# A change to a kernel

A Trainium2 kernel in raw Bass. Each change is traced through the code before it is run; then its result is given, and at the end why.

## The inputs

The reference program's inputs, by name, type and shape:

~~~text
r_dense_features: float32 [512, 128]
ids: int32 [512, 26]
tbl_0: float32 [1000, 128]
tbl_1: float32 [12500, 128]
tbl_2: float32 [1000, 128]
tbl_3: float32 [12500, 128]
tbl_4: float32 [1000, 128]
tbl_5: float32 [1250, 128]
tbl_6: float32 [12500, 128]
tbl_7: float32 [12500, 128]
tbl_8: float32 [125000, 128]
tbl_9: float32 [12500, 128]
tbl_10: float32 [12500, 128]
tbl_11: float32 [12500, 128]
tbl_12: float32 [1250, 128]
tbl_13: float32 [1000, 128]
tbl_14: float32 [1250, 128]
tbl_15: float32 [12500, 128]
tbl_16: float32 [1000, 128]
tbl_17: float32 [1000, 128]
tbl_18: float32 [12500, 128]
tbl_19: float32 [1250, 128]
tbl_20: float32 [1000, 128]
tbl_21: float32 [1000, 128]
tbl_22: float32 [1000, 128]
tbl_23: float32 [1000, 128]
tbl_24: float32 [1000, 128]
tbl_25: float32 [1000, 128]
W_top1: float32 [607, 512]
b_top1: float32 [512]
W_top2: float32 [512, 256]
b_top2: float32 [256]
W_top3: float32 [256, 1]
~~~

## The kernel

This version passes the check below.

~~~python
from contextlib import ExitStack
import concourse.bass as bass
from concourse import mybir
B = 512
D = 128
VOCAB = [1000, 12500, 1000, 12500, 1000, 1250, 12500, 12500, 125000, 12500, 12500, 12500, 1250, 1000,
         1250, 12500, 1000, 1000, 12500, 1250, 1000, 1000, 1000, 1000, 1000, 1000]
NT = len(VOCAB)
F = NT + 1
P = 128
T = B // P
QS = 32
SLOTS = P // 4
H1, H2 = 512, 256
N1, N2 = H1 // P, H2 // P
WARM = 4, 6
HOT_FROM = [0, 0, 0, 0, 0, 0, 0, 2, 2, 2, 2]
HOT = len(HOT_FROM)
EARLY = HOT_FROM.count(0)
HOT_ROWS = min(VOCAB)
HR = 8
HP = HOT_ROWS // HR
HALVES = [slice(0, HR // 2), slice(HR // 2, HR)]
HA = HP // 16 * 16
STEPS = 3 * HR
RAWS = 3
LANDED = 32
SPREAD = [2, 4, 7, HOT]
HOT_TABLES = [i for i in range(NT) if VOCAB[i] == HOT_ROWS][:HOT]
TABLES = HOT_TABLES + [i for i in range(NT) if i not in HOT_TABLES]
FEATURES = [0] + [1 + i for i in TABLES]
FIRST_GATHERED = [sum(t >= start for start in HOT_FROM) for t in range(T)]
ROW0 = [sum(NT - FIRST_GATHERED[u] for u in range(t)) - FIRST_GATHERED[t] for t in range(T)]
ROWS = sum(NT - first for first in FIRST_GATHERED)
GROUPS = [[range(a, min(a + 4, NT)) for a in range(first, NT, 4)] for first in FIRST_GATHERED]
SHIFTS = (F - 1) // 2
ZROWS = F + SHIFTS
PAIRS = F * SHIFTS
PC = 3
KP = PAIRS // PC
PF = F // PC
GRAM_PARTS = 8
PART = SLOTS // GRAM_PARTS
WHOLE = [(0, F, 0), (F, ZROWS, 0)]
SECOND_END = 2 * PF + SHIFTS
PIECES = [(0, PF, 0), (PF + 1, F, PF + 1), (F, SECOND_END, 0), (SECOND_END, ZROWS, SECOND_END - F)]
PIECES_READ = [1, 3, 4]
KEEP_WARM = 4
AFTER_HOT = [[], [("group", 0, 0)], [("group", 0, 1)], [("dense",)], [("group", 0, 2)], [("group", 0, 3)], [("group", 0, 4)]]
ITEMS = []
for _i in range(EARLY):
    ITEMS += [("hot", _i)] + AFTER_HOT[_i]
ITEMS += [("group", 1, 0), ("group", 1, 1), ("group", 1, 2), ("hot", 7), ("group", 1, 3), ("group", 1, 4)]
ITEMS += [("hot", 8), ("group", 2, 0), ("group", 2, 1), ("hot", 9), ("hot", 10), ("group", 2, 2), ("group", 2, 3)]
ITEMS += [("group", 3, 0), ("group", 3, 1), ("group", 3, 2), ("group", 3, 3)]
BANKS, _turned = [], 0
for _item in ITEMS:
    BANKS.append((2 + _item[1] % 2 if _item[1] <= EARLY else 2) if _item[0] == "hot" else _turned % 2)
    _turned += _item[0] != "hot"
BY_VECTOR = [("group", 3, 1)]
EYE, B1 = 0, P
PACKED = B1 + N1
def by_vector(item):
    return item in BY_VECTOR
def hot_columns(i):
    return slice(HOT_FROM[i] * P, B)
def copies(n, vector):
    return sum(by_vector(x) == vector for x in ITEMS[: n + 1])
def hot_done(i):
    return ITEMS.index(("hot", i)) + 1
def zs_done(t, c):
    if t < T - 1:
        return len(WHOLE) * (t + 1)
    return len(WHOLE) * t + PIECES_READ[c]
def pair_rows():
    rows = []
    for f in range(F):
        for k in range(1, SHIFTS + 1):
            lo, hi = sorted((FEATURES[f], FEATURES[(f + k) % F]))
            rows.append(D + lo * F - lo * (lo + 1) // 2 + hi - lo - 1)
    return rows
def build(nc, dense, ids, hot_ids, hot_rows, tables, w1, w2, b2, w3, packed, out, ids_half):
    fp32, bf16, fp16, i32 = mybir.dt.float32, mybir.dt.bfloat16, mybir.dt.float16, mybir.dt.int32
    ALU = mybir.AluOpType
    ACT = mybir.ActivationFunctionType
    with ExitStack() as ctx:
        def sb(name, shape, dt=fp32):
            return ctx.enter_context(nc.sbuf_tensor(name, shape, dt))
        def pb(name, shape):
            return ctx.enter_context(nc.psum_tensor(name, shape, fp32))
        def sem(name):
            return ctx.enter_context(nc.semaphore(name))
        def top(x):
            return x.bitcast(bf16)[..., 1::2]
        idx = sb("idx", [P, T, NT], i32)
        dense_rows = sb("dense_rows", [P, T, D])
        rows = sb("rows", [P, ROWS, D])
        xt = sb("xt", [D, T, P, F])
        xd = sb("xd", [D, T, P])
        small = sb("small", [P, PACKED])
        eye = small[:, EYE : EYE + P]
        b1s = small[:, B1 : B1 + N1]
        hot_row = sb("hot_row", [HP, HR])
        ids_first = sb("ids_first", [1, 2 * B], i32)
        ids16_first = sb("ids16_first", [1, 2 * B], fp16)
        ones16 = sb("ones16", [1, P], fp16)
        ids_rows = sb("ids_rows", [HOT - 2, B], i32)
        ids16 = sb("ids16", [HOT - 2, B], fp16)
        idb = sb("idb", [P, HOT, B], fp16)
        raw = [sb(f"raw{i}", [HP, HR, D]) for i in range(RAWS)]
        rest = [sb(f"rest{i}", [HP, HR, D]) for i in range(2)]
        low = [sb(f"low{i}", [HP, HR, D], bf16) for i in range(2)]
        onehot = [sb(f"onehot{i}", [HP, HR, B], bf16) for i in range(2)]
        idle = sb("idle", [P, 512], bf16)
        zs = sb("zs", [P, ZROWS * QS])
        flat = sb("flat", [P, PAIRS])
        pairs = sb("pairs", [KP, PC, P])
        w1s = sb("w1s", [P, 2 + PC, H1])
        w1d = sb("w1d", [P, H1])
        w2s = sb("w2s", [P, N1, H2])
        ones = sb("ones", [1, P], bf16)
        b2s = sb("b2s", [1, H2])
        b2_rest = sb("b2_rest", [1, H2])
        b2_low = sb("b2_low", [1, H2], bf16)
        w3s = sb("w3s", [P, H2])
        h1 = sb("h1", [P, N1, P])
        weighted = sb("weighted", [P, H2])
        ysq = sb("ysq", [P, T, QS])
        yt = sb("yt", [P, T, QS])
        p_tr = [pb(f"p_tr{i}", [P, 512]) for i in range(2)]
        p_gram = pb("p_gram", [P, SLOTS * QS])
        p_pair = pb("p_pair", [P, 512])
        p_hot = pb("p_hot", [P, 512])
        p_h1 = pb("p_h1", [P, 512])
        p_h2 = pb("p_h2", [P, 512])
        p_items = p_tr + [p_hot, p_h1]
        p_last_pairs = [p_pair, p_tr[0], p_tr[1]]
        s_ids = sem("s_ids")
        s_hot_row = sem("s_hot_row")
        s_ids_first = sem("s_ids_first")
        s_ids16_first = sem("s_ids16_first")
        s_ids_rows = sem("s_ids_rows")
        s_ids16 = sem("s_ids16")
        s_ids_half = sem("s_ids_half")
        s_idb = [sem(f"s_idb{i}") for i in range(len(SPREAD) - 1)]
        s_bcast = sem("s_bcast")
        s_idb_first = sem("s_idb_first")
        s_idb_second = sem("s_idb_second")
        s_dense = sem("s_dense")
        s_small = sem("s_small")
        s_w1d_in = sem("s_w1d_in")
        s_w1p = sem("s_w1p")
        s_w2 = sem("s_w2")
        s_w3 = sem("s_w3")
        s_b2 = sem("s_b2")
        s_b2_rest = sem("s_b2_rest")
        s_b2_parts = sem("s_b2_parts")
        s_first_raw = [sem(f"s_first_raw{h}") for h in range(2)]
        s_raw = [sem(f"s_raw{i}") for i in range(RAWS)]
        s_rows = [[sem(f"s_rows{t}_{g}") for g in range(len(GROUPS[t]))] for t in range(T)]
        s_idle = sem("s_idle")
        s_ones = sem("s_ones")
        s_clear = sem("s_clear")
        s_w1d = sem("s_w1d")
        s_rest = sem("s_rest")
        s_low = sem("s_low")
        s_onehot = sem("s_onehot")
        s_tr = sem("s_tr")
        s_act = sem("s_act")
        s_dve = sem("s_dve")
        s_gram = sem("s_gram")
        s_zs = sem("s_zs")
        s_flat = sem("s_flat")
        s_pt = sem("s_pt")
        s_pairs = sem("s_pairs")
        s_pairs_dve = sem("s_pairs_dve")
        s_l1 = sem("s_l1")
        s_h1 = sem("s_h1")
        s_h1_dve = sem("s_h1_dve")
        s_l2 = sem("s_l2")
        s_sum = sem("s_sum")
        s_y = sem("s_y")
        s_out = sem("s_out")
        block = ctx.enter_context(nc.Block())
        def raw_landed(i):
            return s_raw[i % RAWS], LANDED * (i // RAWS + (i % RAWS != 0))
        @block.sync
        def _(sp):
            def load_hot(i):
                table = tables[HOT_TABLES[i]].rearrange("(p k) d -> p k d", k=HR)
                for part in (slice(0, HA), slice(HA, HP)):
                    sp.dma_start(raw[i % RAWS][part, :, :], table[part, :, :]).then_inc(s_raw[i % RAWS], 16)
            def spread_ids(n):
                a, b = SPREAD[n : n + 2]
                rows_of = bass.AP(ids_half.tensor, ids_half.offset + (a - 2) * B, [[0, P], [B, b - a], [1, B]])
                sp.dma_start(idb[:, a:b, :], rows_of).then_inc(s_idb[n], 16)
            sp.dma_start(idx[:, :, :], ids.rearrange("(t p) f -> p t f", p=P)).then_inc(s_ids, 16)
            first = tables[HOT_TABLES[0]].rearrange("(p k) d -> p k d", k=HR)
            for h, half in enumerate(HALVES):
                for part in (slice(0, HA), slice(HA, HP)):
                    sp.dma_start(raw[0][part, half, :], first[part, half, :]).then_inc(s_first_raw[h], 16)
            sp.wait_ge(s_ids16, 1)
            sp.dma_start(ids_half, ids16[:, :]).then_inc(s_ids_half, 16)
            load_hot(1)
            sp.wait_ge(s_ids_half, 16)
            spread_ids(0)
            load_hot(2)
            sp.dma_start(dense_rows[:, :, :], dense.rearrange("(t p) d -> p t d", p=P)).then_inc(s_dense, 16)
            spread_ids(1)
            w1_pairs = w1[2 * D :, :].rearrange("(c p) n -> p c n", p=KP)
            w2_rows = w2.rearrange("(k p) n -> p k n", p=P)
            for i in range(RAWS, HOT):
                sp.wait_ge(s_tr, hot_done(i - RAWS))
                load_hot(i)
                if i == RAWS:
                    sp.dma_start(w1s[:, 0:2, :], w1[0 : 2 * D, :].rearrange("(k p) n -> p k n", p=D)).then_inc(s_w1d_in, 16)
                    spread_ids(2)
                elif i <= RAWS + PC:
                    c = i - RAWS - 1
                    sp.dma_start(w1s[0:KP, 2 + c, :], w1_pairs[:, c, :]).then_inc(s_w1p, 16)
                elif i == RAWS + PC + 1:
                    sp.dma_start(w2s[:, :, :], w2_rows).then_inc(s_w2, 16)
            for t in range(T):
                sp.wait_ge(s_y, t + 1)
                sp.dma_start(out[t * P : (t + 1) * P, :].rearrange("(q s) o -> q (s o)", s=QS), yt[0:P:QS, t, :]).then_inc(s_out, 16)
            sp.wait_ge(s_out, 16 * T)
        @block.gpsimd
        def _(pool):
            pool.wait_ge(s_ids, 16)
            for t in range(T):
                for g, group in enumerate(GROUPS[t]):
                    for j in group:
                        pool.indirect_dma_start(
                            rows[:, ROW0[t] + j, :], None, tables[TABLES[j]],
                            bass.IndirectOffsetOnAxis(ap=idx[:, t, j : j + 1], axis=0),
                        ).then_inc(s_rows[t][g], 16)
        def copy_out(copy, n):
            kind, *which = ITEMS[n]
            bank = p_items[BANKS[n]]
            if kind == "group":
                t, g = which
                size, f = len(GROUPS[t][g]), 1 + GROUPS[t][g][0]
                dst = xt[:, t, :, f : f + size].rearrange("d b f -> d f b")
                return copy(dst, bank[:, 0 : size * P].rearrange("d (f b) -> d f b", f=size))
            f, t0 = (1 + which[0], HOT_FROM[which[0]]) if which else (0, 0)
            return copy(xt[:, t0:, :, f], bank[:, t0 * P :].rearrange("d (t b) -> d t b", b=P))
        @block.scalar
        def _(act):
            act.dma_start(ids_first[:, :], hot_ids[0:2, :].rearrange("(o a) b -> o (a b)", o=1)).then_inc(s_ids_first, 16)
            act.dma_start(hot_row[:, :], hot_rows).then_inc(s_hot_row, 16)
            act.dma_start(ids_rows[:, :], hot_ids[2:, :]).then_inc(s_ids_rows, 16)
            act.dma_start(small[:, :], packed).then_inc(s_small, 16)
            act.dma_start(b2s[:, :], b2).then_inc(s_b2, 16)
            act.dma_start(w3s[:, :], w3.to_broadcast([P, H2])).then_inc(s_w3, 16)
            act.wait_ge(s_bcast, 2)
            nc.scalar.copy(idb[0:HP, 1, :], p_tr[1][0:HP, :]).then_inc(s_idb_second, 1)
            def copy_here(*item):
                n = ITEMS.index(item)
                act.wait_ge(s_tr, n + 1)
                if item == ("dense",):
                    nc.scalar.copy(xd[:, :, :], p_items[BANKS[n]][:, :].rearrange("d (t b) -> d t b", b=P))
                copy_out(nc.scalar.copy, n).then_inc(s_act, 1)
            def pick(t, c, end):
                z = zs[:, :]
                shift = 1 if t == T - 1 and c == 0 else QS
                z = bass.AP(z.tensor, z.offset + shift + c * PF * (QS + 1), [z.ap[0], [QS + 1, (end - c) * PF], [shift, SHIFTS]])
                act.wait_ge(s_zs, zs_done(t, end - 1))
                if t:
                    act.wait_ge(s_pt, t)
                once = flat[:, c * KP : end * KP].rearrange("p (f k) -> p f k", k=SHIFTS)
                nc.scalar.copy(once, z).then_inc(s_flat, 1)
            def pairs_out(t):
                act.wait_ge(s_pt, t + 1)
                if t:
                    act.wait_ge(s_l1, t)
                for a, b in ((0, 1), (1, PC)):
                    turned = p_pair[0:KP, a * P : b * P].rearrange("p (c b) -> p c b", b=P)
                    nc.scalar.copy(pairs[:, a:b, :], turned).then_inc(s_pairs, 1)
            def relu(t, outputs):
                act.wait_ge(s_l1, t + 1)
                if t:
                    act.wait_ge(s_l2, t)
                for n in outputs:
                    nc.scalar.activation(h1[:, n, :], p_h1[:, n * P : (n + 1) * P], ACT.Relu,
                                         bias=b1s[:, n : n + 1]).then_inc(s_h1, 1)
            for i in range(EARLY):
                copy_here("hot", i)
                for item in AFTER_HOT[i]:
                    copy_here(*item)
            act.wait_ge(s_small, 16)
            copy_here("group", 1, 0)
            copy_here("group", 1, 1)
            copy_here("group", 1, 2)
            copy_here("hot", 7)
            pick(0, 0, PC)
            pairs_out(0)
            copy_here("group", 1, 3)
            copy_here("group", 1, 4)
            relu(0, range(N1))
            copy_here("hot", 8)
            copy_here("group", 2, 0)
            copy_here("group", 2, 1)
            copy_here("hot", 9)
            pick(1, 0, PC)
            copy_here("hot", 10)
            pairs_out(1)
            copy_here("group", 2, 2)
            copy_here("group", 2, 3)
            relu(1, range(N1))
            copy_here("group", 3, 0)
            pick(2, 0, PC)
            pairs_out(2)
            relu(2, range(N1))
            copy_here("group", 3, 2)
            copy_here("group", 3, 3)
            def last_pairs_out(c):
                act.wait_ge(s_pt, T + c)
                nc.scalar.copy(pairs[:, c, :], p_last_pairs[c][0:KP, 0:P]).then_inc(s_pairs, 1)
            pick(T - 1, 0, 1)
            act.wait_ge(s_l1, T - 1)
            last_pairs_out(0)
            pick(T - 1, 1, 2)
            pick(T - 1, 2, 3)
            last_pairs_out(2)
            relu(T - 1, range(N1 // 2))
        @block.vector
        def _(dve):
            nc.vector.memset(idle[:, :], 0.0).then_inc(s_idle, 1)
            nc.vector.memset(ones16[:, :], 1.0)
            dve.wait_ge(s_ids_first, 16)
            nc.vector.tensor_copy(ids16_first[:, :], ids_first[:, :]).then_inc(s_ids16_first, 1)
            dve.wait_ge(s_ids_rows, 16)
            nc.vector.tensor_copy(ids16[:, :], ids_rows[:, :]).then_inc(s_ids16, 1)
            nc.vector.memset(ones[:, :], 1.0).then_inc(s_ones, 1)
            nc.vector.memset(ysq[:, :, :], 0.0)
            dve.wait_ge(s_bcast, 1)
            nc.vector.tensor_copy(idb[0:HP, 0, :], p_tr[0][0:HP, :]).then_inc(s_idb_first, 1)
            dve.wait_ge(s_hot_row, 16)
            def compare(i):
                if i == 0:
                    dve.wait_ge(s_idb_first, 1)
                elif i == 1:
                    dve.wait_ge(s_idb_second, 1)
                else:
                    dve.wait_ge(s_idb[sum(i >= start for start in SPREAD) - 1], 16)
                if i >= 2:
                    dve.wait_ge(s_tr, hot_done(i - 2))
                cols = hot_columns(i)
                for k in range(HR):
                    nc.vector.tensor_scalar(onehot[i % 2][:, k, cols], idb[0:HP, i, cols], hot_row[:, k : k + 1], None,
                                            ALU.is_equal).then_inc(s_onehot, 1)
            def split(i):
                if i:
                    dve.wait_ge(*raw_landed(i))
                for h, half in enumerate(HALVES):
                    if i == 0:
                        dve.wait_ge(s_first_raw[h], LANDED)
                    words = raw[i % RAWS][:, half, :]
                    nc.vector.tensor_sub(rest[i % 2][:, half, :], words, top(words)).then_inc(s_rest, 1)
                for h, half in enumerate(HALVES):
                    dve.wait_ge(s_rest, 2 * i + h + 1)
                    words = rest[i % 2][:, half, :]
                    nc.vector.tensor_sub(low[i % 2][:, half, :], words, top(words)).then_inc(s_low, 1)
            def turn_gram(t):
                z = zs[:, :].rearrange("p (g f) -> p g f", f=QS)
                gram = p_gram[:, :].rearrange("p (s g) -> p g s", g=QS)
                dve.wait_ge(s_gram, t + 1)
                if t:
                    dve.wait_ge(s_flat, t)
                for a, b, g in WHOLE if t < T - 1 else PIECES:
                    nc.vector.transpose(z[:, a:b, :], gram[:, g : g + b - a, :]).then_inc(s_zs, 1)
            def copy_here(*item):
                n = ITEMS.index(item)
                dve.wait_ge(s_tr, n + 1)
                copy_out(nc.vector.tensor_copy, n).then_inc(s_dve, 1)
            def results_out(t):
                if t == 0:
                    dve.wait_ge(s_w3, 16)
                dve.wait_ge(s_l2, t + 1)
                nc.vector.scalar_tensor_tensor(weighted[:, :], p_h2[:, 0:H2], 0.0, w3s[:, :], ALU.max, ALU.mult,
                                               accum_out=ysq[:, t, 0:1]).then_inc(s_sum, 1)
                dve.wait_ge(s_sum, t + 1)
                nc.vector.transpose(yt[:, t, :], ysq[:, t, :]).then_inc(s_y, 1)
            for i in range(EARLY + 2):
                if i == 3:
                    dve.wait_ge(s_b2, 16)
                    nc.vector.tensor_sub(b2_rest[:, :], b2s[:, :], top(b2s[:, :])).then_inc(s_b2_rest, 1)
                    dve.wait_ge(s_b2_rest, 1)
                    nc.vector.tensor_sub(b2_low[:, :], b2_rest[:, :], top(b2_rest[:, :])).then_inc(s_b2_parts, 1)
                if i == 4:
                    nc.vector.memset(p_gram[:, :], 0.0).then_inc(s_clear, 1)
                if i == 6:
                    dve.wait_ge(s_w1d_in, 16)
                    nc.vector.tensor_add(w1d[:, :], w1s[:, 0, :], w1s[:, 1, :]).then_inc(s_w1d, 1)
                compare(i)
                split(i)
            turn_gram(0)
            compare(9)
            split(9)
            compare(10)
            split(10)
            results_out(0)
            turn_gram(1)
            results_out(1)
            turn_gram(2)
            copy_here("group", 3, 1)
            results_out(2)
            turn_gram(3)
            dve.wait_ge(s_pt, T + 1)
            dve.wait_ge(s_l1, T - 1)
            nc.vector.tensor_copy(pairs[:, 1, :], p_last_pairs[1][0:KP, 0:P]).then_inc(s_pairs_dve, 1)
            dve.wait_ge(s_l1, T + 1)
            dve.wait_ge(s_l2, T - 1)
            for n in range(N1 // 2, N1):
                nc.vector.tensor_scalar(h1[:, n, :], p_hot[:, (n - 2) * P : (n - 1) * P], b1s[:, n : n + 1], 0.0,
                                        ALU.add, ALU.max).then_inc(s_h1_dve, 1)
            results_out(T - 1)
        @block.tensor
        def _(pe):
            order = []
            def through(last, *item):
                order.append(item)
                assert ITEMS[len(order) - 1] == item
                last.then_inc(s_tr, 1)
            def bank_free(n):
                if BANKS[n] in BANKS[:n]:
                    last = max(m for m in range(n) if BANKS[m] == BANKS[n])
                    vector = by_vector(ITEMS[last])
                    pe.wait_ge(s_dve if vector else s_act, copies(last, vector))
            def features_copied(t):
                n = max(n for n, x in enumerate(ITEMS) if x[0] == "group" and x[1] == t or x[0] == "hot" and HOT_FROM[x[1]] <= t)
                pe.wait_ge(s_act, copies(n, False))
                if copies(n, True):
                    pe.wait_ge(s_dve, copies(n, True))
            def select(i, a=0, b=STEPS):
                n = ITEMS.index(("hot", i))
                cols = hot_columns(i)
                if a == 0:
                    bank_free(n)
                    if i:
                        pe.wait_ge(*raw_landed(i))
                for step in range(a, b):
                    j, k = divmod(step, HR)
                    h = k // (HR // 2)
                    if j == 0 and i < EARLY:
                        pe.wait_ge(s_onehot, HR * i + k + 1)
                    elif step == 0:
                        pe.wait_ge(s_onehot, HR * (i + 1))
                    if k % (HR // 2) == 0:
                        if j == 0 and i == 0:
                            pe.wait_ge(s_first_raw[h], LANDED)
                        elif j == 1:
                            pe.wait_ge(s_rest, 2 * i + h + 1)
                        elif j == 2:
                            pe.wait_ge(s_low, 2 * i + h + 1)
                    part = top(raw[i % RAWS][:, k, :]) if j == 0 else top(rest[i % 2][:, k, :]) if j == 1 else low[i % 2][:, k, :]
                    last = nc.tensor.matmul(p_items[BANKS[n]][:, cols], part, onehot[i % 2][:, k, cols],
                                            start=step == 0, stop=step == STEPS - 1)
                if b == STEPS:
                    through(last, "hot", i)
            def turn_dense():
                n = ITEMS.index(("dense",))
                bank_free(n)
                pe.wait_ge(s_dense, 16)
                for t in range(T):
                    last = nc.tensor.transpose(p_items[BANKS[n]][:, t * P : (t + 1) * P], dense_rows[:, t, :], eye)
                through(last, "dense")
            def turn_group(t, g):
                n = ITEMS.index(("group", t, g))
                if (t, g) == (0, 0):
                    pe.wait_ge(s_idb_first, 1)
                elif (t, g) == (0, 1):
                    pe.wait_ge(s_idb_second, 1)
                bank_free(n)
                pe.wait_ge(s_rows[t][g], 16 * len(GROUPS[t][g]))
                for m, j in enumerate(GROUPS[t][g]):
                    last = nc.tensor.transpose(p_items[BANKS[n]][:, m * P : (m + 1) * P], rows[:, ROW0[t] + j, :], eye)
                through(last, "group", t, g)
            def gram(t, part):
                if part == 0:
                    features_copied(t)
                    if t:
                        pe.wait_ge(s_zs, zs_done(t - 1, PC - 1))
                    else:
                        pe.wait_ge(s_clear, 1)
                for s in range(part * PART, (part + 1) * PART):
                    for q in range(4):
                        x = xt[:, t, q * SLOTS + s, :]
                        last = nc.tensor.matmul(p_gram[q * QS : q * QS + F, s * QS : s * QS + F], x, x, start=True, stop=True)
                if part == GRAM_PARTS - 1:
                    last.then_inc(s_gram, 1)
            def layer1_bank(t, n):
                if t == T - 1 and n >= N1 // 2:
                    return p_hot[:, (n - 2) * P : (n - 1) * P]
                return p_h1[:, n * P : (n + 1) * P]
            def layer1_dense(t, outputs=range(N1)):
                for n in outputs:
                    if n == 0:
                        if t:
                            pe.wait_ge(s_h1, N1 * t)
                        else:
                            pe.wait_ge(s_w1d, 1)
                            pe.wait_ge(s_act, copies(ITEMS.index(("hot", EARLY)), False))
                    nc.tensor.matmul(layer1_bank(t, n), w1d[:, n * P : (n + 1) * P], xd[:, t, :],
                                     start=n == 0 or t == T - 1 and n == N1 // 2, stop=False, skip_group_check=True)
            def turn_pairs(t, c, bank):
                pe.wait_ge(s_flat, t + (c + 1 if t == T - 1 else 1))
                return nc.tensor.transpose(bank, flat[:, c * KP : (c + 1) * KP], eye)
            def turn_all_pairs(t):
                if t:
                    pe.wait_ge(s_pairs, 2 * t)
                for c in range(PC):
                    last = turn_pairs(t, c, p_pair[0:KP, c * P : (c + 1) * P])
                last.then_inc(s_pt, 1)
            def layer1(t, n, c):
                return nc.tensor.matmul(layer1_bank(t, n), w1s[0:KP, 2 + c, n * P : (n + 1) * P], pairs[:, c, :],
                                        start=False, stop=c == PC - 1, skip_group_check=True)
            def layer1_first(t):
                if t == 0:
                    pe.wait_ge(s_w1p, 16 * PC)
                pe.wait_ge(s_pairs, 2 * t + 1)
                for n in range(N1):
                    layer1(t, n, 0)
            def layer1_others(t):
                pe.wait_ge(s_pairs, 2 * t + 2)
                for n in range(N1):
                    for c in range(1, PC):
                        last = layer1(t, n, c)
                last.then_inc(s_l1, 1)
            def layer2_bias(t):
                if t == 0:
                    pe.wait_ge(s_w2, 16)
                    pe.wait_ge(s_b2_parts, 1)
                    pe.wait_ge(s_ones, 1)
                else:
                    pe.wait_ge(s_y, t)
                for n, part in enumerate((top(b2s[:, :]), top(b2_rest[:, :]), b2_low[:, :])):
                    nc.tensor.matmul(p_h2[:, 0:H2], ones[:, :], part, start=n == 0, stop=False)
            def layer2(t, k):
                if t == T - 1 and k >= N1 // 2:
                    pe.wait_ge(s_h1_dve, k - 1)
                else:
                    pe.wait_ge(s_h1, N1 * t + k + 1)
                last = nc.tensor.matmul(p_h2[:, 0:H2], h1[:, k, :], w2s[:, k, :], start=False, stop=k == N1 - 1)
                if k == N1 - 1:
                    last.then_inc(s_l2, 1)
            def keep_warm(bank, count):
                for _ in range(count):
                    nc.tensor.matmul(bank[:, :], idle[:, 0:P], idle[:, :], start=True, stop=True)
            pe.wait_ge(s_idle, 1)
            keep_warm(p_h1, WARM[0])
            pe.wait_ge(s_ids16_first, 1)
            for n in range(2):
                nc.tensor.matmul(p_tr[n][0:HP, :], ones16[:, 0:HP], ids16_first[:, n * B : (n + 1) * B],
                                 start=True, stop=True).then_inc(s_bcast, 1)
            keep_warm(p_h1, WARM[1])
            for i in range(EARLY):
                select(i)
                if i == 0:
                    pe.wait_ge(s_small, 16)
                for kind, *which in AFTER_HOT[i]:
                    if kind == "dense":
                        turn_dense()
                    else:
                        turn_group(*which)
            select(7, 0, HR)
            for part in range(GRAM_PARTS):
                gram(0, part)
                select(7, HR + 2 * part, HR + 2 * part + 2)
                if part in (1, 3, 5):
                    turn_group(1, part // 2)
            select(8, 0, 2 * HR)
            layer1_dense(0)
            turn_all_pairs(0)
            turn_group(1, 3)
            layer1_first(0)
            turn_group(1, 4)
            layer1_others(0)
            gram(1, 0)
            select(8, 2 * HR, 2 * HR + 4)
            gram(1, 1)
            select(8, 2 * HR + 4)
            gram(1, 2)
            layer2_bias(0)
            layer2(0, 0)
            turn_group(2, 0)
            gram(1, 3)
            layer2(0, 1)
            select(9, 0, 4)
            gram(1, 4)
            layer2(0, 2)
            select(9, 4, 8)
            gram(1, 5)
            layer2(0, 3)
            select(9, 8, 12)
            turn_group(2, 1)
            gram(1, 6)
            select(9, 12, 18)
            gram(1, 7)
            select(9, 18)
            layer1_dense(1)
            select(10)
            turn_all_pairs(1)
            turn_group(2, 2)
            layer1_first(1)
            turn_group(2, 3)
            layer1_others(1)
            layer2_bias(1)
            layer2(1, 0)
            for part in range(GRAM_PARTS):
                gram(2, part)
                if part < N1 - 1:
                    layer2(1, part + 1)
                elif part < 2 * N1 - 1:
                    layer1_dense(2, [part - N1 + 1])
                if part == 5:
                    turn_group(3, 0)
            turn_group(3, 1)
            turn_all_pairs(2)
            layer1_first(2)
            layer1_others(2)
            layer2_bias(2)
            for k in range(N1):
                layer2(2, k)
            turn_group(3, 2)
            turn_group(3, 3)
            for part in range(GRAM_PARTS):
                gram(T - 1, part)
                if part < N1:
                    layer1_dense(T - 1, [part])
            layer2_bias(T - 1)
            keep_warm(p_tr[1], KEEP_WARM)
            pe.wait_ge(s_pairs, 2 * (T - 1))
            turn_pairs(T - 1, 0, p_last_pairs[0][0:KP, 0:P]).then_inc(s_pt, 1)
            pe.wait_ge(s_pairs, 2 * T - 1)
            layer1(T - 1, 0, 0)
            turn_pairs(T - 1, 1, p_last_pairs[1][0:KP, 0:P]).then_inc(s_pt, 1)
            layer1(T - 1, 1, 0)
            turn_pairs(T - 1, 2, p_last_pairs[2][0:KP, 0:P]).then_inc(s_pt, 1)
            layer1(T - 1, 2, 0)
            layer1(T - 1, 3, 0)
            pe.wait_ge(s_pairs_dve, 1)
            for n in range(N1):
                layer1(T - 1, n, 1)
            pe.wait_ge(s_pairs, 2 * T)
            for n in range(N1):
                last = layer1(T - 1, n, 2)
                if n % 2:
                    last.then_inc(s_l1, 1)
            for k in range(N1):
                layer2(T - 1, k)
def kernel(**inputs):
    import numpy as np
    import concourse.bacc as bacc
    from concourse.bass_utils import run_bass_kernel_spmd as run
    nc = bacc.Bacc("TRN2", target_bir_lowering=False, num_devices=1)
    arrays = {}
    def given(name, a):
        a = np.ascontiguousarray(a)
        arrays[name] = a
        return nc.dram_tensor(name, a.shape, mybir.dt.from_np(a.dtype), kind="ExternalInput").ap()
    w1 = np.asarray(inputs["W_top1"])
    order = list(range(D)) + list(range(w1.shape[0] - D, w1.shape[0])) + pair_rows()
    rows = np.arange(HOT_ROWS, dtype=np.float32).reshape(HP, HR)
    packed = np.concatenate([np.eye(P, dtype=np.float32), np.asarray(inputs["b_top1"]).reshape(N1, P).T], axis=1)
    args = [
        given("dense", inputs["r_dense_features"]),
        given("ids_", np.asarray(inputs["ids"])[:, TABLES]),
        given("hot_ids", np.asarray(inputs["ids"])[:, HOT_TABLES].T),
        given("hot_rows", rows),
        [given(f"table{i}", inputs[f"tbl_{i}"]) for i in range(NT)],
        given("w1", w1[order]),
        given("w2", inputs["W_top2"]),
        given("b2", np.asarray(inputs["b_top2"]).reshape(1, H2)),
        given("w3", np.asarray(inputs["W_top3"]).reshape(1, H2)),
        given("packed", packed),
        nc.dram_tensor("out", (B, 1), mybir.dt.float32, kind="ExternalOutput").ap(),
        nc.dram_tensor("ids_half", (HOT - 2, B), mybir.dt.float16).ap(),
    ]
    build(nc, *args)
    return run(nc, [arrays], core_ids=[0]).results[0]["out"]
~~~

## The check

Each version is built for the chip and then run in the instruction-level simulator with its race detector on. The run must end, and the outputs must be finite and agree with the reference within bounds. A version can fail by a data race, a semaphore race, a deadlock, NaN or inf, wrong values, a read of memory that it has not written, or a refusal by the build. The simulator fills memory that was never written with NaN and refuses most reads of bytes that still belong to an earlier tile.

## Change 1, to the kernel above

~~~diff
--- before.py
+++ after.py
@@ -14,7 +14,7 @@
 H1, H2 = 512, 256
 N1, N2 = H1 // P, H2 // P
 WARM = 4, 6
-HOT_FROM = [0, 0, 0, 0, 0, 0, 0, 2, 2, 2, 2]
+HOT_FROM = [0, 0, 0, 0, 0, 0, 0, 2, 2]
 HOT = len(HOT_FROM)
 EARLY = HOT_FROM.count(0)
 HOT_ROWS = min(VOCAB)
@@ -45,19 +45,18 @@
 SECOND_END = 2 * PF + SHIFTS
 PIECES = [(0, PF, 0), (PF + 1, F, PF + 1), (F, SECOND_END, 0), (SECOND_END, ZROWS, SECOND_END - F)]
 PIECES_READ = [1, 3, 4]
-KEEP_WARM = 4
+KEEP_WARM = 6
 AFTER_HOT = [[], [("group", 0, 0)], [("group", 0, 1)], [("dense",)], [("group", 0, 2)], [("group", 0, 3)], [("group", 0, 4)]]
 ITEMS = []
 for _i in range(EARLY):
     ITEMS += [("hot", _i)] + AFTER_HOT[_i]
 ITEMS += [("group", 1, 0), ("group", 1, 1), ("group", 1, 2), ("hot", 7), ("group", 1, 3), ("group", 1, 4)]
-ITEMS += [("hot", 8), ("group", 2, 0), ("group", 2, 1), ("hot", 9), ("hot", 10), ("group", 2, 2), ("group", 2, 3)]
-ITEMS += [("group", 3, 0), ("group", 3, 1), ("group", 3, 2), ("group", 3, 3)]
+ITEMS += [("hot", 8)] + [("group", 2, g) for g in range(5)] + [("group", 3, g) for g in range(5)]
 BANKS, _turned = [], 0
 for _item in ITEMS:
     BANKS.append((2 + _item[1] % 2 if _item[1] <= EARLY else 2) if _item[0] == "hot" else _turned % 2)
     _turned += _item[0] != "hot"
-BY_VECTOR = [("group", 3, 1)]
+BY_VECTOR = [("group", 3, 1), ("group", 3, 3)]
 EYE, B1 = 0, P
 PACKED = B1 + N1
 def by_vector(item):
@@ -300,19 +299,18 @@
             copy_here("hot", 8)
             copy_here("group", 2, 0)
             copy_here("group", 2, 1)
-            copy_here("hot", 9)
             pick(1, 0, PC)
-            copy_here("hot", 10)
             pairs_out(1)
             copy_here("group", 2, 2)
             copy_here("group", 2, 3)
+            copy_here("group", 2, 4)
             relu(1, range(N1))
             copy_here("group", 3, 0)
             pick(2, 0, PC)
             pairs_out(2)
+            copy_here("group", 3, 2)
             relu(2, range(N1))
-            copy_here("group", 3, 2)
-            copy_here("group", 3, 3)
+            copy_here("group", 3, 4)
             def last_pairs_out(c):
                 act.wait_ge(s_pt, T + c)
                 nc.scalar.copy(pairs[:, c, :], p_last_pairs[c][0:KP, 0:P]).then_inc(s_pairs, 1)
@@ -339,12 +337,8 @@
             def compare(i):
                 if i == 0:
                     dve.wait_ge(s_idb_first, 1)
-                elif i == 1:
+                else:
                     dve.wait_ge(s_idb_second, 1)
-                else:
-                    dve.wait_ge(s_idb[sum(i >= start for start in SPREAD) - 1], 16)
-                if i >= 2:
-                    dve.wait_ge(s_tr, hot_done(i - 2))
                 cols = hot_columns(i)
                 for k in range(HR):
                     nc.vector.tensor_scalar(onehot[i % 2][:, k, cols], idb[0:HP, i, cols], hot_row[:, k : k + 1], None,
@@ -361,6 +355,23 @@
                     dve.wait_ge(s_rest, 2 * i + h + 1)
                     words = rest[i % 2][:, half, :]
                     nc.vector.tensor_sub(low[i % 2][:, half, :], words, top(words)).then_inc(s_low, 1)
+            def mixed(i):
+                parts = raw[i % RAWS], rest[i % 2], low[i % 2]
+                dve.wait_ge(s_idb[sum(i >= start for start in SPREAD) - 1], 16)
+                dve.wait_ge(s_tr, hot_done(i - 2))
+                cols = hot_columns(i)
+                for n in range(4):
+                    for k in (2 * n, 2 * n + 1):
+                        nc.vector.tensor_scalar(onehot[i % 2][:, k, cols], idb[0:HP, i, cols], hot_row[:, k : k + 1], None,
+                                                ALU.is_equal).then_inc(s_onehot, 1)
+                    level, h = divmod(n, 2)
+                    if n == 0:
+                        dve.wait_ge(*raw_landed(i))
+                    if level:
+                        dve.wait_ge(s_rest, 2 * i + h + 1)
+                    words = parts[level][:, HALVES[h], :]
+                    nc.vector.tensor_sub(parts[level + 1][:, HALVES[h], :], words, top(words)).then_inc(
+                        s_low if level else s_rest, 1)
             def turn_gram(t):
                 z = zs[:, :].rearrange("p (g f) -> p g f", f=QS)
                 gram = p_gram[:, :].rearrange("p (s g) -> p g s", g=QS)
@@ -381,30 +392,29 @@
                                                accum_out=ysq[:, t, 0:1]).then_inc(s_sum, 1)
                 dve.wait_ge(s_sum, t + 1)
                 nc.vector.transpose(yt[:, t, :], ysq[:, t, :]).then_inc(s_y, 1)
-            for i in range(EARLY + 2):
-                if i == 3:
-                    dve.wait_ge(s_b2, 16)
-                    nc.vector.tensor_sub(b2_rest[:, :], b2s[:, :], top(b2s[:, :])).then_inc(s_b2_rest, 1)
-                    dve.wait_ge(s_b2_rest, 1)
-                    nc.vector.tensor_sub(b2_low[:, :], b2_rest[:, :], top(b2_rest[:, :])).then_inc(s_b2_parts, 1)
+            for i in range(HOT):
                 if i == 4:
                     nc.vector.memset(p_gram[:, :], 0.0).then_inc(s_clear, 1)
                 if i == 6:
                     dve.wait_ge(s_w1d_in, 16)
                     nc.vector.tensor_add(w1d[:, :], w1s[:, 0, :], w1s[:, 1, :]).then_inc(s_w1d, 1)
-                compare(i)
-                split(i)
+                if i < 2:
+                    compare(i)
+                    split(i)
+                else:
+                    mixed(i)
+            dve.wait_ge(s_b2, 16)
+            nc.vector.tensor_sub(b2_rest[:, :], b2s[:, :], top(b2s[:, :])).then_inc(s_b2_rest, 1)
+            dve.wait_ge(s_b2_rest, 1)
+            nc.vector.tensor_sub(b2_low[:, :], b2_rest[:, :], top(b2_rest[:, :])).then_inc(s_b2_parts, 1)
             turn_gram(0)
-            compare(9)
-            split(9)
-            compare(10)
-            split(10)
             results_out(0)
             turn_gram(1)
             results_out(1)
             turn_gram(2)
             copy_here("group", 3, 1)
             results_out(2)
+            copy_here("group", 3, 3)
             turn_gram(3)
             dve.wait_ge(s_pt, T + 1)
             dve.wait_ge(s_l1, T - 1)
@@ -569,8 +579,8 @@
                 select(7, HR + 2 * part, HR + 2 * part + 2)
                 if part in (1, 3, 5):
                     turn_group(1, part // 2)
+            layer1_dense(0)
             select(8, 0, 2 * HR)
-            layer1_dense(0)
             turn_all_pairs(0)
             turn_group(1, 3)
             layer1_first(0)
@@ -580,31 +590,22 @@
             select(8, 2 * HR, 2 * HR + 4)
             gram(1, 1)
             select(8, 2 * HR + 4)
-            gram(1, 2)
             layer2_bias(0)
-            layer2(0, 0)
-            turn_group(2, 0)
-            gram(1, 3)
-            layer2(0, 1)
-            select(9, 0, 4)
-            gram(1, 4)
-            layer2(0, 2)
-            select(9, 4, 8)
-            gram(1, 5)
-            layer2(0, 3)
-            select(9, 8, 12)
+            for part in range(2, GRAM_PARTS):
+                gram(1, part)
+                if part < 2 + N1:
+                    layer2(0, part - 2)
+                if part == 5:
+                    turn_group(2, 0)
             turn_group(2, 1)
-            gram(1, 6)
-            select(9, 12, 18)
-            gram(1, 7)
-            select(9, 18)
             layer1_dense(1)
-            select(10)
+            keep_warm(p_hot, KEEP_WARM)
             turn_all_pairs(1)
             turn_group(2, 2)
             layer1_first(1)
             turn_group(2, 3)
             layer1_others(1)
+            turn_group(2, 4)
             layer2_bias(1)
             layer2(1, 0)
             for part in range(GRAM_PARTS):
@@ -616,20 +617,22 @@
                 if part == 5:
                     turn_group(3, 0)
             turn_group(3, 1)
+            keep_warm(p_hot, KEEP_WARM)
             turn_all_pairs(2)
+            turn_group(3, 2)
             layer1_first(2)
             layer1_others(2)
             layer2_bias(2)
             for k in range(N1):
                 layer2(2, k)
-            turn_group(3, 2)
             turn_group(3, 3)
+            layer1_dense(T - 1)
+            layer2_bias(T - 1)
+            turn_group(3, 4)
+            keep_warm(p_pair, KEEP_WARM)
             for part in range(GRAM_PARTS):
                 gram(T - 1, part)
-                if part < N1:
-                    layer1_dense(T - 1, [part])
-            layer2_bias(T - 1)
-            keep_warm(p_tr[1], KEEP_WARM)
+            keep_warm(p_tr[1], 3)
             pe.wait_ge(s_pairs, 2 * (T - 1))
             turn_pairs(T - 1, 0, p_last_pairs[0][0:KP, 0:P]).then_inc(s_pt, 1)
             pe.wait_ge(s_pairs, 2 * T - 1)
~~~

### Trace

1. The diff, in order.
- `HOT_FROM` drops to 9 entries, so `HOT`, `SPREAD`, `FIRST_GATHERED`, `ROWS`, `GROUPS` and the shapes of `idb`, `ids16`, `ids_half` change.
- `KEEP_WARM` goes 4 to 6; `ITEMS`, hence `BANKS`, is rewritten; `BY_VECTOR` gains `("group", 3, 3)`.
- Scalar queue: hot 9 and 10 go; `("group", 2, 4)`, `("group", 3, 4)` come; (3, 2) moves before `relu(2)`; (3, 3) leaves.
- Vector queue: `compare` serves only 0 and 1; `mixed(i)` replaces compare and split for 2..8; the `b2` split moves after the loop; `copy_here("group", 3, 3)` is added.
- Tensor queue: `layer1_dense(0)` moves before `select(8)`; gram(1) is re-interleaved; `keep_warm(p_hot, ...)` appears twice, `keep_warm(p_pair, ...)` once; the tail is reordered.

2. Shapes. `SPREAD` is [2, 4, 7, 9], three `s_idb` semaphores. `FIRST_GATHERED` = [7, 7, 9, 9]; groups per tile 5 each: tile 2 has 9-12, 13-16, 17-20, 21-24, 25. `ROWS` = 19+19+17+17 = 72, was 68: `rows` grows by 2048 bytes a partition. `idb` loses 2·512·2 = 2048 bytes. `ids_half` has 7 rows; `spread_ids(2)` reads rows 5..6. The space does not grow.

3. Loads on sync. `range(3, 9)`: i = 3 brings w1d and `spread_ids(2)`, 4..6 bring `s_w1p` (48), 7 brings `s_w2`. All of `s_w1p` and `s_w2` are still issued, so no wait on them starves.

4. Does the tensor order match `ITEMS`, which `through` asserts? Indices: hot6 11, g04 12, g10 13, g11 14, g12 15, hot7 16, g13 17, g14 18, hot8 19, g20..g24 20..24, g30..g34 25..29. On the tensor queue: g10, g11, g12 at gram(0) parts 1, 3, 5, hot7 at part 7, g13, g14, hot8 at `select(8, 2 * HR + 4)`, g20 at part 5, g21, g22, g23, g24, g30, g31, g32, g33, g34. It matches.

5. `mixed(i)`, i = 2: it waits `s_idb[0]` ≥ 16 and `hot_done(0)` = 1. n = 0: onehot k 0, 1, raw wait, rest half 0 (`s_rest` 5). n = 1: k 2, 3, rest half 1 (6). n = 2: k 4, 5, wait `s_rest` ≥ 5, low half 0. n = 3: k 6, 7, wait 6, low half 1. Totals per i remain 8, 2, 2. `select` waits `s_onehot` ≥ 8i+k+1, `s_rest` ≥ 2i+h+1, `s_low` ≥ 2i+h+1, so every operand is waited for under its own semaphore. At i = 8: `s_idb[2]` and `hot_done(6)` = 12, met by the early loop; raw 2 third landing, 32·(2+1) = 96. Overwriting onehot, rest and low of i-2 follows that item's last matmul. It holds.

6. `b2` split moved: `layer2_bias(0)` waits `s_b2_parts`; the split precedes `turn_gram(0)` and depends only on loads. No cycle there.

7. `layer1_dense(0)` earlier: bank `p_h1` held hot7 (bank 2+7%2 = 3). It waits `s_act` ≥ copies(16) = 17 and `s_w1d`; the scalar queue copies hot7 before `pick(0, ...)`. hot8 sits in bank 2, `p_hot`, whose previous item hot6 is waited by `bank_free`. Closed.

8. `results_out(0)` before `turn_gram(1)`: it waits `s_l2` ≥ 1, signalled at gram(1) part 5. That needs `relu(0)`, which needs `s_l1` ≥ 1, all before gram(1, 0). gram(1) needs only `s_zs` ≥ 2 from `turn_gram(0)`. No cycle.

9. First `keep_warm(p_hot, KEEP_WARM)`, after `layer1_dense(1)`. It writes all 512 columns of `p_hot`. The last contents are hot8, columns 256..511, read by `copy_here("hot", 8)` on the scalar queue, which raises `s_act` to 20. Which tensor wait before the keep-warm requires 20?
- gram(1, 0): `features_copied(1)`; the highest item is g14 (hot8 starts at tile 2), copies(18) = 19; `s_zs` ≥ 2.
- `layer2_bias(0)`: `s_w2`, `s_b2_parts`, `s_ones`.
- `layer2(0, k)`: `s_h1` ≥ 1..4, from `relu(0)`, which the scalar queue runs before the hot8 copy.
- g20: the turned counter is 11, bank 1; previous item g13, copies(17) = 18; plus rows.
- g21: counter 12, bank 0; previous g14, copies(18) = 19; plus rows.
- `layer1_dense(1)`: `s_h1` ≥ 4, `relu(0)` again.
- `keep_warm` has no wait.
None reaches 20. The first that does is g22, bank 1, previous g20, 21, and it comes after the keep-warm.

10. Could another path order it? The `s_rows` increments come from gather DMAs waiting only on `s_ids`; `s_w2` follows `hot_done(4)`. The vector signals waited for, `s_zs` from `turn_gram(0)` and `s_b2_parts`, precede the hot8 copy. So the scalar read of `p_hot` and the six matmuls into it are unordered. The removed `select(9)` carried `bank_free`, which waited for the hot8 copy; that wait went with it. The gap in time is large (gram parts 2..7), yet nothing enforces it. The Trainium skill's PSUM page says TensorE writing a bank while ScalarE reads it raises a collision, and asks for a semaphore guard by bank.

11. The other keep-warms. Second `p_hot`: g22 and later waited past `s_act` 20, so the copy is done. `p_pair` before gram(3): `layer1_others(2)` waited `s_pairs` ≥ 6. `p_tr[1]` at the end: `features_copied(3)` waits all scalar copies and `s_dve` ≥ 2. These close.

12. Tail: g33 bank 1 follows g31, `s_dve` ≥ 1; g34 bank 0 follows g32 on the scalar queue; `layer2_bias(T - 1)` waits `s_y` ≥ 3, reached from `results_out(2)` before the vector copy of (3, 3). `layer1_dense(T - 1)` waits `s_h1` ≥ 12, from `relu(2)`, before (3, 4). No cycle.

13. Weighing: shapes, counts and item order hold, and no deadlock appears. The single fault is the first keep-warm into `p_hot` against the scalar copy of hot8, unordered on every schedule. Values would probably be right by timing, so the forecast is a data race reported by the detector.

Verdict before the run: it fails with a data race (chance of passing: 7 in 100).

### Result

The version failed with a data race.

~~~text
PsumBankConflict: PSUM bank conflict (core 0): PE WRITE(p_hot) and the earlier Activation READ(p_hot) both use PSUM bank 5, partitions 0-31, and nothing orders them: the earlier instruction is Activation instruction #35 and engine PE is only synchronized with Activation instructions through #34.
Prior Instruction I-380 : ACT TensorCopy wait:S[s_tr]>=20 out=[dt.float32@xt_set+6921:[[13824, 128], [27, 256]]] in=[dt.float32@p_hot_set+256:[[512, 128], [1, 256]]]  update:S[s_act]++1
Current Instruction I-1384 :  PE Matmult out=[dt.float32@p_hot_set:[[512, 128], [1, 512]]] in=[dt.bfloat16@idle_set:[[512, 128], [1, 512]], dt.bfloat16@idle_set:[[512, 128], [1, 128]]] start_tensor_calc=True stop_tensor_calc=True tile_size=(128, 128) tile_position=(0, 0) 
~~~

## Trying a fix

Step 9 names this fault, and step 10 shows that nothing else orders it: I-380, the hot 8 copy waiting `s_tr` ≥ 20, is Activation #35; PE reached only #34 before I-1384, the first `keep_warm(p_hot, KEEP_WARM)`. PE needs `s_act` ≥ 20.

~~~diff
--- before.py
+++ after.py
@@ -600,4 +600,5 @@
             turn_group(2, 1)
             layer1_dense(1)
+            pe.wait_ge(s_act, copies(ITEMS.index(("hot", HOT - 1)), False))
             keep_warm(p_hot, KEEP_WARM)
             turn_all_pairs(1)
~~~

`copies(19, False)` is 20, the increment of the hot 8 copy itself, so all six matmuls follow its read. That copy needs `relu(0)` and `s_tr` ≥ 20, both fed by earlier PE work, so no cycle arises. Later `s_act` increments follow the counted ones on one queue. The second `p_hot` keep-warm is covered by `turn_group(2, 2)`. A fault hidden further along remains the main risk, though the tail's counts close. Chance of passing: 90 in 100.

The patched version passed the check.

The pass confirms that waiting for the hot 8 copy closes the conflict, and shows no second fault in the simulator; the patched version was not run on a chip. It cures the fault; its price is that the dummy matmuls can no longer start before that copy has ended. Moving the keep-warm below `turn_all_pairs(1)` would also order it, though that was not run: the `s_flat` ≥ 2 waited for there comes from `pick(1, 0, PC)`, behind the copy.

## Why change 1 failed

The Trainium skill's page on PSUM gives the rule: a TensorE write and a ScalarE read of one bank and quadrant must be ordered by a semaphore. Before the change, `bank_free` in `select(9, 0, 4)` kept it for the hot 8 copy; the new `keep_warm(p_hot, KEEP_WARM)` has no such wait. On a chip an overlap raises `PSUM_COLLISION` and can corrupt the read, and matmuls that ran ahead of the copy would leave it zeros to read, since `idle` holds zeros. Neither was tried on a chip.

The trace in hindsight. The forecast of a data race was right, and by the true cause. Steps 9 and 10 decided it, by finding no tensor wait that reaches the hot 8 copy and naming the removed `select(9)` as the lost guard.

Some steps are loose. In step 5, `s_onehot` ≥ 8i+k+1 holds for the early items only; for hot 7 and 8 `select` waits for all 8(i+1) at its first step, which is stronger. In step 8, `gram(1, 0)` needs more than `s_zs` ≥ 2: it also waits for `s_act` ≥ 19, as step 9 lists, and that makes no cycle. Steps 9 and 10 leave out the waits of `select(8)` for `s_low` ≥ 17 and 18; `mixed(8)` raises these before `turn_gram(0)` on the vector queue, so they do not order the copy either. Step 9 is right that `turn_group(2, 2)` makes the first wait on `s_act` past 20; `turn_all_pairs(1)`, above it, is already ordered after the copy through `s_flat`. It too stands below the keep-warm, so the conclusion holds.

The patched version adds one wait and passes. In the simulator, `mixed`, the reordered vector queue, the other keep-warms and the tail were therefore not faults.

To carry over. When a dummy matmul is aimed at a bank, or the work that used to reuse the bank is removed, find the last read or write by each other engine in that bank and the quadrants that the matmul writes. Then check that an earlier wait on the tensor queue, direct or through another semaphore, is ordered after each of them.
